# A change to a kernel

A Trainium2 kernel in raw Bass. Each change is traced through the code before it is run; then its result is given, and at the end why.

## The inputs

From the reference program:

~~~python
kernel_name = 'mk_hybrid_d1_jaxref_r4_1c4de5'
~~~

The reference program's inputs, by name, type and shape:

~~~text
L0_attn_a_x: float32 [1, 2048, 512]
L0_attn_a_w_project: float32 [1536, 512]
L0_attn_a_w_out: float32 [512, 512]
L0_attn_b_time_decay: float32 [512]
L0_attn_b_time_first: float32 [512]
L0_attn_b_time_mix_k: float32 [1, 1, 512]
L0_attn_b_time_mix_v: float32 [1, 1, 512]
L0_attn_b_time_mix_r: float32 [1, 1, 512]
L0_attn_b_key_w: float32 [512, 512]
L0_attn_b_value_w: float32 [512, 512]
L0_attn_b_receptance_w: float32 [512, 512]
L0_attn_b_output_w: float32 [512, 512]
L0_ffn_gate_w: float32 [512, 32]
L0_ffn_w_gate: float32 [32, 512, 352]
L0_ffn_w_up: float32 [32, 512, 352]
L0_ffn_w_down: float32 [32, 352, 512]
L0_ffn_sw_gate: float32 [512, 704]
L0_ffn_sw_up: float32 [512, 704]
L0_ffn_sw_down: float32 [704, 512]
~~~

## The kernel

This version passes the check below. Parts that the changes do not touch are left out, as marked.

~~~python
from contextlib import ExitStack
import numpy as np
import concourse.bass as bass
from concourse import mybir
F32 = mybir.dt.float32
F32R = mybir.dt.float32r
BF16 = mybir.dt.bfloat16
I32 = mybir.dt.int32
U32 = mybir.dt.uint32
ALU = mybir.AluOpType
ACT = mybir.ActivationFunctionType
AX = mybir.AxisListType
P = 128
T = 2048
D = 512
KD = D // P
NT = T // P
BT = 4
NB = NT // BT
BW = BT * P
NH = 16
HD = D // NH
# ... lines 23 to 25 left out
class Chain:
    def __init__(self, eng, sem):
        self.eng, self.sem, self.n = eng, sem, 0
    def step(self, instruction):
        instruction.then_inc(self.sem, 1)
        self.n += 1
    def wait(self):
        self.eng.wait_ge(self.sem, self.n)
    def link(self, instruction):
        self.step(instruction)
        self.wait()
class Kernel:
    def __init__(self, nc):
        self.nc, self.sems = nc, []
    def sem(self, name):
        self.sems.append(self.nc.alloc_semaphore(name=name))
        return self.sems[-1]
# ... lines 43 to 46 left out
    def dram(self, name, shape, dt=F32):
        return self.nc.dram_tensor(name, shape, dt, kind="Internal").ap()
def rows(ap):
    return ap.rearrange("(t p) d -> p t d", p=P)
class Norm:
    def __init__(self, k, name, scope, n_blocks=NB):
# ... lines 53 to 58 left out
        self.half = scope.enter_context(nc.sbuf_tensor(f"{name}_half", [P, n_blocks, BT], F32))
# ... lines 60 to 74 left out
    def vector_rstd(self, chain, b):
        v = chain.eng
        v.wait_ge(self.std_ready, b + 1)
        chain.link(v.reciprocal(self.r0[:, b, :], self.std[:, b, :]))
        chain.link(v.tensor_tensor(self.half[:, b, :], self.r0[:, b, :], self.r0[:, b, :], ALU.mult))
        chain.link(v.tensor_tensor(self.half[:, b, :], self.half[:, b, :], self.var[:, b, :], ALU.mult))
        chain.link(v.tensor_scalar(self.half[:, b, :], self.half[:, b, :], -0.5, 1.5, ALU.mult, ALU.add))
        chain.link(v.tensor_tensor(self.rstd[:, b, :], self.r0[:, b, :], self.half[:, b, :], ALU.mult))
    def vector_normalize(self, v, b, t, out, x):
        return v.tensor_scalar(out, x, self.mean_var[:, b, t, 0:1], self.rstd[:, b, t:t + 1],
                               ALU.subtract, ALU.mult)
def make_identity(pool, ident, blank_sem, done_sem):
    pool.memset(ident, 0.0).then_inc(blank_sem, 1)
    pool.wait_ge(blank_sem, 1)
    pool.affine_select(out=ident, in_=ident, compare_op=ALU.not_equal, fill=1.0, base=0,
                       pattern=[[-1, P]], channel_multiplier=1).then_inc(done_sem, 1)
def stage_qkv(k, x, wqkv, ident, values, qk_hi, qk_lo):
    nc = k.nc
    with ExitStack() as s:
        def sb(name, shape, dt=F32):
            return s.enter_context(nc.sbuf_tensor(name, shape, dt))
        x_in = sb("a_x", [P, NT, D])
        xn = sb("a_xn", [P, NT, D])
        xT = sb("a_xT", [P, KD, T])
        w = sb("a_w", [P, KD, 3 * D])
# ... lines 100 to 103 left out
        p_turn = s.enter_context(nc.psum_tensor("a_p_turn", [P, 2, BW], F32))
        p_mm = s.enter_context(nc.psum_tensor("a_p_mm", [P, 4, BW], F32))
# ... lines 106 to 116 left out
        v_ready = k.sem("a_v_ready")
        stored = [k.sem(f"a_stored{i}") for i in range(NS)]
        NQK = 2 * D // P
        PER = NQK + BT
        x_rows = rows(x)
        with nc.Block() as block:
            @block.sync
            def _(sp):
# ... lines 125 to 128 left out
                for b in range(NB):
                    for c in range(NQK):
                        n = b * NQK + c
                        sp.wait_ge(hi_ready, n + 1)
                        sp.dma_start(qk_hi[c * P:(c + 1) * P, b * BW:(b + 1) * BW], hi[:, n % NS, :].bitcast(F32)).then_inc(stored[n % NS], 16)
                        sp.wait_ge(lo_ready, n + 1)
                        sp.dma_start(qk_lo[c * P:(c + 1) * P, b * BW:(b + 1) * BW], lo[:, n % NS, :].bitcast(F32)).then_inc(stored[n % NS], 16)
# ... lines 136 to 138 left out
            def _(pool):
                make_identity(pool, ident, blank, ident_ready)
            @block.scalar
            def _(act):
                norm.scalar_root(act, 0)
                for b in range(NB):
                    if b + 1 < NB:
                        norm.scalar_root(act, b + 1)
                    for i in range(PER):
                        n = b * PER + i
                        act.wait_ge(product, n + 1)
                        if i < NQK:
# ... lines 151 to 153 left out
                            act.activation(hi[:, q % NS, :], p_mm[:, n % 4, :], ACT.Copy).then_inc(hi_ready, 1)
                        else:
                            t = b * BT + i - NQK
                            act.activation(values[:, t, :], p_mm[:, n % 4, :], ACT.Copy).then_inc(v_ready, 1)
            @block.vector
            def _(v):
                chain = Chain(v, steps)
                def front(b):
# ... lines 162 to 166 left out
                    for c in range(KD):
                        n = b * KD + c
                        v.wait_ge(turned, n + 1)
                        v.tensor_copy(xT[:, c, b * BW:(b + 1) * BW], p_turn[:, n % 2, :]).then_inc(xT_ready, 1)
                front(0)
                for b in range(NB):
                    if b + 1 < NB:
                        front(b + 1)
                    for c in range(NQK):
# ... lines 176 to 179 left out
                        v.tensor_tensor(lo[:, q % NS, :], p_mm[:, (b * PER + c) % 4, :], hi[:, q % NS, :].bitcast(F32), ALU.subtract).then_inc(lo_ready, 1)
            @block.tensor
            def _(pe):
                def turn(b):
                    pe.wait_ge(normed, (b + 1) * BT)
                    for c in range(KD):
# ... lines 186 to 188 left out
                        for t in range(BT):
                            m = pe.transpose(p_turn[:, n % 2, t * P:(t + 1) * P], xn[:, b * BT + t, c * P:(c + 1) * P], ident)
# ... lines 191 to 194 left out
                for b in range(NB):
                    pe.wait_ge(xT_ready, (b + 1) * KD)
                    for i in range(PER):
                        if i == 3 and b + 1 < NB:
                            turn(b + 1)
                        n = b * PER + i
                        if n >= 4:
                            f = n - 4
                            fb, fi = f // PER, f % PER
                            if fi < NQK:
                                pe.wait_ge(lo_ready, fb * NQK + fi + 1)
                            else:
                                pe.wait_ge(v_ready, fb * BT + fi - NQK + 1)
                        for c in range(KD):
                            if i < NQK:
                                m = pe.matmul(p_mm[:, n % 4, :], w[:, c, i * P:(i + 1) * P], xT[:, c, b * BW:(b + 1) * BW],
                                              start=(c == 0), stop=(c == KD - 1))
                            else:
                                t = b * BT + i - NQK
                                m = pe.matmul(p_mm[:, n % 4, :], xT[:, c, t * P:(t + 1) * P], w[:, c, 2 * D:3 * D],
                                              start=(c == 0), stop=(c == KD - 1))
                        m.then_inc(product, 1)
def stage_attention(k, ident, values, qk_hi, qk_lo, shift_rows, heads_out):
    nc = k.nc
# ... lines 219 to 272 stand in the diff
        shift_ready = k.sem("b_shift_ready")
        shift_turned = k.sem("b_shift_turned")
        shift_copied = k.sem("b_shift_copied")
        shift_stored = k.sem("b_shift_stored")
        shift_loaded = k.sem("b_shift_loaded")
        cols_ready = k.sem("b_cols_ready")
        probs_ready = k.sem("b_probs_ready")
        probs_free = k.sem("b_probs_free")
        out_free = k.sem("b_out_free")
# ... lines 282 to 306 stand in the diff
                pool.affine_select(out=mask[:], in_=zeros_b[:], compare_op=ALU.is_ge, fill=MASKED,
# ... lines 308 to 389 stand in the diff
                    v.wait_ge(chain_max, n * 2 + 1)
                    v.tensor_copy(shift[:, 0, :].bitcast(F32R), neg_max[:]).then_inc(chain_max, 1)
                    v.wait_ge(chain_max, n * 2 + 2)
# ... lines 393 to 420 stand in the diff
                        head_out(n, NB - 1)
            @block.tensor
            def _(pe):
# ... lines 424 to 489 stand in the diff
                        for m in range(NSTEP - LAG, NSTEP):
                            products(n, i, m)
                        pe.wait_ge(shift_copied, n + 2)
                        turn_out(n, NB - 1)
def stage_attn_out(k, x, wo, ident, heads, resid):
    nc = k.nc
    with ExitStack() as s:
        def sb(name, shape, dt=F32):
            return s.enter_context(nc.sbuf_tensor(name, shape, dt))
        w = sb("c_w", [P, KD, D])
        heads_t = sb("c_heads_t", [P, 2, KD, P])
        p_turn = s.enter_context(nc.psum_tensor("c_p_turn", [P, 2, KD, P], F32))
        p_mm = s.enter_context(nc.psum_tensor("c_p_mm", [P, 2, D], F32))
        x_loaded, w_loaded = k.sem("c_x_loaded"), k.sem("c_w_loaded")
        turned, turned_copied = k.sem("c_turned"), k.sem("c_turned_copied")
        product, added = k.sem("c_product"), k.sem("c_added")
        with nc.Block() as block:
            @block.sync
            def _(sp):
# ... lines 509 to 511 left out
            def _(act):
                for t in range(NT):
# ... lines 514 to 516 left out
                    act.activation(heads_t[:, t % 2, :, :], p_turn[:, t % 2, :, :], ACT.Copy).then_inc(turned_copied, 1)
# ... lines 518 to 524 left out
            def _(pe):
                def turn(t):
                    if t >= 2:
                        pe.wait_ge(turned_copied, t - 1)
                    for c in range(KD):
                        m = pe.transpose(p_turn[:, t % 2, c, :], heads[:, t, c * P:(c + 1) * P], ident)
# ... lines 531 to 542 left out
E = 32
# ... lines 544 to 547 left out
M = 352
# ... lines 549 to 554 left out
MAX_TILES = T * TOPK // P + MIN_TILES * E
# ... lines 556 to 560 left out
ROWS = T + P
UP = KD * 2 * M
WORDS = UP + MC * D
# ... lines 564 to 566 left out
class Dispatch:
    def __init__(self, k, scope, name):
        def sb(what, shape, dt):
            return scope.enter_context(k.nc.sbuf_tensor(f"{name}_{what}", shape, dt))
# ... lines 571 to 578 left out
def stage_router(k, name, ident, resid, gate_w, shared_up, shared_down, xn_rows, acc_rows, disp):
    nc = k.nc
    with ExitStack() as s:
        def sb(what, shape, dt=F32):
            return s.enter_context(nc.sbuf_tensor(f"{name}_{what}", shape, dt))
        xn = sb("xn", [P, 2 * BT, D])
        xT = sb("xT", [P, KD, T])
        wg = sb("wg", [P, KD, E])
        wup = sb("wup", [P, KD, 2, SM])
        wdown = sb("wdown", [P, FULL + 1, D])
        zero_row = sb("zero_row", [P, D])
# ... lines 590 to 594 left out
        down = sb("down", [P, 2, D])
        acc = sb("acc", [P, 2, D])
# ... lines 597 to 648 left out
        def sem(what):
            return k.sem(f"{name}_{what}")
# ... lines 651 to 664 left out
        with nc.Block() as block:
            @block.sync
            def _(sp):
# ... lines 668 to 673 left out
                sp.dma_start(xn_rows[T:ROWS, :], zero_row[:]).then_inc(spare_stored, 16)
                sp.dma_start(acc_rows[T:ROWS, :], zero_row[:]).then_inc(spare_stored, 16)
# ... lines 676 to 686 left out
            def _(pool):
# ... lines 688 to 697 left out
                pool.iota(spare1[:], [[1, 1]], base=T + 1, channel_multiplier=1, allow_small_or_imprecise_dtypes=True).then_inc(consts, 1)
# ... lines 699 to 702 left out
                for b in range(NB):
                    for f in range(NF):
# ... lines 705 to 710 left out
                        pool.tensor_tensor(hidden[0:z, b % 2, f, :], act_gate[0:z, n % NG, :], up[0:z, n % NG, :], ALU.mult).then_inc(hidden_ready, 1)
# ... lines 712 to 718 left out
            def _(act):
                def shared_hidden(b, f):
# ... lines 721 to 727 left out
                    act.activation(up[0:z, n % NG, :], p_mm[0:z, 2 * (n % 2) + 1, :], ACT.Copy).then_inc(up_copied, 1)
# ... lines 729 to 733 left out
                act.activation(score[:], top[:, :, 0:TOPK], ACT.Exp, scale=-1.0).then_inc(exp_ready, 1)
                for b in range(NB):
                    for f in range(NB - 1 if b == 0 else 0, NF):
                        shared_hidden(b, f)
                    for i in range(BT):
# ... lines 739 to 742 left out
                        act.activation(down[:, t % 2, :], p_down[:], ACT.Copy).then_inc(down_copied, 1)
            @block.vector
            def _(v):
# ... lines 746 to 818 left out
                for n, (kk, t) in enumerate(hots):
# ... lines 820 to 822 left out
                    v.tensor_scalar(row_hot[:, r, :], iota_p[:], row_of[:, kk, t:t + 1], None, ALU.is_equal).then_inc(hot_ready, 1)
                    v.tensor_scalar(tile_hot[:, r, 0, :], iota_t[:, 0:TILES], tile_of[:, kk, t:t + 1], token1[:, t:t + 1], ALU.is_equal, ALU.mult).then_inc(hot_ready, 1)
                    v.tensor_scalar(tile_hot[:, r, 1, :], iota_t[:, 0:TILES], tile_of[:, kk, t:t + 1], weight[:, t, kk:kk + 1], ALU.is_equal, ALU.mult).then_inc(hot_ready, 1)
# ... lines 826 to 843 left out
                def multiple_of(out, of, modulus, by, add):
                    scaled, shift = (171.0, 9) if modulus == 3 else (1.0, 1)
# ... lines 846 to 931 left out
def stage_experts(k, name, ident, weights, xn_rows, acc_rows, disp):
    nc = k.nc
    with ExitStack() as s:
        def sb(what, shape, dt=F32):
            return s.enter_context(nc.sbuf_tensor(f"{name}_{what}", shape, dt))
# ... lines 937 to 950 left out
        p_turn = s.enter_context(nc.psum_tensor(f"{name}_p_turn", [P, KD, P], F32))
# ... lines 952 to 955 left out
        def sem(what):
            return k.sem(f"{name}_{what}")
        consts, loaded = sem("consts"), sem("loaded")
# ... lines 959 to 975 left out
        with nc.Block() as block:
            @block.sync
            def _(sp):
                def load(e, at):
                    sp.dma_start(raw[:, bass.ds(at, WORDS)], weights[bass.ds(e, 1), :, :].rearrange("e p w -> (e p) w")).then_inc(loaded, 16)
                for e in range(RAW):
                    load(e, e * WORDS)
                    sp.wait_ge(loaded, (e + 1) * 16)
                with sp.Fori(RAW, E) as e:
                    sp.wait_ge(split_done, number(sp, disp.release[0:1, bass.ds(e, 1)], TILES + MIN_TILES))
                    sp.sem_inc(raw_free, 1)
                    load(e, (e % RAW) * WORDS)
                    sp.wait_ge(loaded, (e + 1) * 16)
                    sp.sem_inc(raw_free, 1)
            @block.gpsimd
            def _(pool):
                def gather(t, i):
                    pool.tensor_copy(ids_in[:, i:i + 1], disp.row_ids[:, bass.ds(t, 1)]).then_inc(ids_in_ready, 1)
                    pool.wait_ge(ids_in_ready, t + 1)
                    pool.sem_inc(gather_order, 1)
                    pool.indirect_dma_start(out=rows_in[:, i, :], out_offset=None, in_=xn_rows,
                                            in_offset=bass.IndirectOffsetOnAxis(ap=ids_in[:, i:i + 1].bitcast(U32), axis=0)).then_inc(gathered[i], 16)
                def add(t, i):
# ... lines 999 to 1001 left out
                    pool.tensor_copy(ids_out[:, i:i + 1], disp.row_ids[:, bass.ds(t, 1)]).then_inc(ids_out_ready, 1)
# ... lines 1003 to 1031 left out
            def _(act):
                def copy_rows(t, i):
                    act.wait_ge(turned, t + 1)
                    act.activation(rows_hi[:, i, :, :], p_turn[:], ACT.Copy).then_inc(rows_hi_ready, 1)
# ... lines 1036 to 1038 left out
                def split_next(t):
# ... lines 1040 to 1042 left out
                    act.wait_ge(loaded, (expert + 1) * 16)
# ... lines 1044 to 1049 left out
                    act.activation(hi[:, bass.ds(place, PIECE)], raw[:, bass.ds(source, PIECE)], ACT.Copy).then_inc(split_hi_ready, 1)
                def copy_hidden(t, i):
                    act.wait_ge(hidden_turned, t + 1)
                    act.activation(hidden_hi[:, i, :, :], p_hid[:], ACT.Copy).then_inc(hidden_hi_ready, 1)
                def scale_y(t, i, n):
                    act.wait_ge(tiles_done, t + 1)
                    act.wait_ge(y_free, t + 1)
                    act.activation(y[:, n, :], p_y[:, i, :], ACT.Copy, scale=disp.row_weights[:, bass.ds(t, 1)]).then_inc(y_ready, 1)
                n_turns = turns(act)
                copy_rows(0, 0)
                act.wait_ge(loaded, 16)
                for piece in range(2):
                    act.activation(hi[:, piece * PIECE:(piece + 1) * PIECE], raw[:, piece * PIECE:(piece + 1) * PIECE], ACT.Copy).then_inc(split_hi_ready, 1)
                copy_rows(1, 1)
                act.wait_ge(loaded, 32)
                act.activation(hi[:, WORDS:WORDS + PIECE], raw[:, WORDS:WORDS + PIECE], ACT.Copy).then_inc(split_hi_ready, 1)
# ... lines 1066 to 1083 left out
            def _(v):
                def rest_of_rows(t, i):
                    v.wait_ge(rows_hi_ready, t + 1)
                    v.tensor_tensor(rows_lo[:, i, :, :], p_turn[:], rows_hi[:, i, :, :].bitcast(F32), ALU.subtract).then_inc(rows_lo_ready, 1)
                def multiply(t, i):
                    v.wait_ge(gate_ready, t + 1)
                    v.wait_ge(products_ready, 2 * t + 2)
                    v.tensor_tensor(hidden[:, i, 0:M], gate[:, i, :], p_up[:, i, 0:M], ALU.mult).then_inc(hidden_ready, 1)
                def rest_of_piece(t):
# ... lines 1093 to 1095 left out
                    v.tensor_tensor(lo[:, bass.ds(place, PIECE)], raw[:, bass.ds(source, PIECE)], hi[:, bass.ds(place, PIECE)].bitcast(F32),
                                    ALU.subtract).then_inc(split_done, 1)
                def rest_of_hidden(t, i):
                    v.wait_ge(hidden_hi_ready, t + 1)
                    v.tensor_tensor(hidden_lo[:, i, :, :], p_hid[:], hidden_hi[:, i, :, :].bitcast(F32), ALU.subtract).then_inc(hidden_lo_ready, 1)
# ... lines 1101 to 1103 left out
                for n, at in enumerate((0, PIECE)):
                    v.wait_ge(split_hi_ready, n + 1)
                    v.tensor_tensor(lo[:, at:at + PIECE], raw[:, at:at + PIECE], hi[:, at:at + PIECE].bitcast(F32), ALU.subtract).then_inc(split_done, 1)
                rest_of_rows(1, 1)
                v.wait_ge(split_hi_ready, FIRST_PIECES)
                v.tensor_tensor(lo[:, WORDS:WORDS + PIECE], raw[:, WORDS:WORDS + PIECE], hi[:, WORDS:WORDS + PIECE].bitcast(F32), ALU.subtract).then_inc(split_done, 1)
# ... lines 1110 to 1177 left out
def stage_rwkv(k, ident, x_rows, mixes, decay, first, w_kvr, w_out, out_rows):
    nc = k.nc
    K_, V_, R_ = range(3)
    with ExitStack() as s:
        def sb(what, shape, dt=F32):
            return s.enter_context(nc.sbuf_tensor(f"r_{what}", shape, dt))
# ... lines 1184 to 1205 left out
        p_turn = s.enter_context(nc.psum_tensor("r_p_turn", [P, 2, BW], F32))
        p_mm = s.enter_context(nc.psum_tensor("r_p_mm", [P, 4, BW], F32))
        p_out = s.enter_context(nc.psum_tensor("r_p_out", [P, 2, D], F32))
        def sem(what):
            return k.sem(f"r_{what}")
# ... lines 1211 to 1221 left out
        with nc.Block() as block:
# ... lines 1223 to 1244 left out
            def _(pool):
                chain = Chain(pool, pool_steps)
                for b in range(NB):
                    kb, vb = kvr[:, K_, b % 2], kvr[:, V_, b % 2]
                    pool.wait_ge(pp_ready, (b + 1) * KD)
                    pool.tensor_tensor(take[:], kb, pp[:, :, 1:BW + 1], ALU.subtract).then_inc(take_exponent, 1)
# ... lines 1251 to 1253 left out
                    pool.tensor_tensor(e2[:], kb, peak[:], ALU.subtract).then_inc(e2_exponent, 1)
                    pool.wait_ge(weights_ready, 2 * (b + 1))
                    pool.wait_ge(copied, b * NPROD + 2 * KD)
                    pool.tensor_tensor(ev[:], take[:], vb, ALU.mult).then_inc(ev_ready, 1)
# ... lines 1258 to 1264 left out
            def _(act):
                def scale_mixes(b, j):
# ... lines 1267 to 1270 left out
                    for c in range(KD):
                        act.activation(mixed[:, n % NMIX, c, :], xT[:, b % 2, c, 1:BW + 1], ACT.Copy,
                                       scale=mix[:, j, c:c + 1]).then_inc(scaled, 1)
                def copy_products(b, j):
                    for c in range(KD):
# ... lines 1276 to 1279 left out
                        act.activation(kvr[:, j, b % 2, c, :], p_mm[:, n % 4, :], ACT.Exp if j == R_ else ACT.Copy,
                                       scale=-1.0 if j == R_ else 1.0).then_inc(copied, 1)
                def weights(b):
                    act.wait_ge(keep_exponent, (b + 1) * KD)
                    act.activation(keep[:], keep[:], ACT.Exp).then_inc(weights_ready, 1)
                    act.wait_ge(take_exponent, b + 1)
                    act.activation(take[:], take[:], ACT.Exp).then_inc(weights_ready, 1)
                def e_weights(b):
                    act.wait_ge(e1_exponent, b + 1)
                    act.activation(e1[:], e1[:], ACT.Exp).then_inc(e_ready, 1)
                    act.wait_ge(e2_exponent, b + 1)
                    for c in range(KD):
                        act.activation(e2[:, c, :], e2[:, c, :], ACT.Exp, bias=u[:, c:c + 1]).then_inc(e_ready, 1)
                norm.scalar_root(act, 0)
                act.wait_ge(vec_loaded, 48)
                act.activation(w[:], w[:], ACT.Exp).then_inc(w_exp, 1)
# ... lines 1296 to 1317 left out
            def _(v):
                chain = Chain(v, steps)
                def front(b):
# ... lines 1321 to 1329 left out
                    for c in range(KD):
                        n = b * KD + c
                        v.wait_ge(turned, n + 1)
                        v.tensor_copy(xT[:, b % 2, c, 1:BW + 1], p_turn[:, n % 2, :]).then_inc(xT_ready, 1)
                def finish_mix(b, j):
                    n = b * 3 + j
                    for c in range(KD):
                        v.wait_ge(scaled, n * KD + c + 1)
                        v.scalar_tensor_tensor(mixed[:, n % NMIX, c, :], xT[:, b % 2, c, 0:BW], mix1[:, j, c:c + 1],
                                               mixed[:, n % NMIX, c, :], ALU.mult, ALU.add).then_inc(mixed_ready, 1)
                def recurrence_1(b):
# ... lines 1341 to 1345 left out
                    else:
                        v.wait_ge(fraction_ready, b)
                        for carry in (pp, aa, bb):
                            chain.step(v.tensor_copy(carry[:, :, 0:1], carry[:, :, BW:BW + 1]))
                    chain.wait()
                    v.wait_ge(copied, b * NPROD + KD)
                    for c in range(KD):
                        v.tensor_tensor_scan(pp[:, c, 1:BW + 1], w[:, c:c + 1].to_broadcast([P, BW]), kb[:, c, :], pp[:, c, 0:1],
# ... lines 1354 to 1359 left out
                    for c in range(KD):
                        v.scalar_tensor_tensor(keep[:, c, :], pp[:, c, 0:BW], w[:, c:c + 1], pp[:, c, 1:BW + 1], ALU.add, ALU.subtract).then_inc(keep_exponent, 1)
                    v.wait_ge(peak_ready, (b + 1) * KD)
                    v.tensor_tensor(e1[:], pp[:, :, 0:BW], peak[:], ALU.subtract).then_inc(e1_exponent, 1)
                def recurrence_2(b):
                    v.wait_ge(weights_ready, 2 * (b + 1))
                    for c in range(KD):
                        v.tensor_tensor_scan(bb[:, c, 1:BW + 1], keep[:, c, :], take[:, c, :], bb[:, c, 0:1], ALU.mult, ALU.add).then_inc(scans_done, 1)
                    v.wait_ge(ev_ready, b + 1)
                    for c in range(KD):
                        v.tensor_tensor_scan(aa[:, c, 1:BW + 1], keep[:, c, :], ev[:, c, :], aa[:, c, 0:1], ALU.mult, ALU.add).then_inc(scans_done, 1)
                def recurrence_3(b):
# ... lines 1372 to 1374 left out
                    chain.link(v.tensor_tensor(peak[:], e1[:], bb[:, :, 0:BW], ALU.mult))
                    chain.link(v.tensor_tensor(peak[:], peak[:], e2[:], ALU.add))
                    v.wait_ge(copied, (b + 1) * NPROD)
                    chain.link(v.scalar_tensor_tensor(peak[:], kvr[:, R_, b % 2], 1.0, peak[:], ALU.add, ALU.mult))
                    chain.link(v.reciprocal(peak[:], peak[:]))
                    v.wait_ge(fraction_ready, b + 1)
                    v.tensor_tensor(kvr[:, R_, b % 2], keep[:], peak[:], ALU.mult).then_inc(y_ready, 1)
                def add_out(b):
                    for t in range(b * BT, (b + 1) * BT):
                        v.wait_ge(out_ready, t + 1)
                        v.wait_ge(x_add_loaded[t % 2], 16 * (t // 2 + 1))
                        v.tensor_tensor(x_add[:, t % 2, :], p_out[:, t % 2, :], x_add[:, t % 2, :], ALU.add).then_inc(out_added, 1)
                front(0)
                v.wait_ge(w_exp, 1)
                chain.step(v.tensor_scalar(w[:], w[:], -1.0, None, ALU.mult))
                chain.step(v.tensor_scalar(mix1[:], mix[:], -1.0, 1.0, ALU.mult, ALU.add))
# ... lines 1391 to 1413 left out
            def _(pe):
                def turn(b):
                    pe.wait_ge(normed, (b + 1) * BT)
                    for c in range(KD):
# ... lines 1418 to 1420 left out
                        for t in range(BT):
                            m = pe.transpose(p_turn[:, n % 2, t * P:(t + 1) * P], xn[:, t, c * P:(c + 1) * P], ident)
# ... lines 1423 to 1433 left out
                def output(b):
                    pe.wait_ge(y_ready, b + 1)
                    for i in range(BT):
# ... lines 1437 to 1439 left out
                        for c in range(KD):
                            m = pe.matmul(p_out[:, t % 2, :], kvr[:, R_, b % 2, c, i * P:(i + 1) * P], wo[:, c, :], start=(c == 0), stop=(c == KD - 1))
# ... lines 1442 to 1457 left out
def lay_ffn(inputs):
    a = {n: np.asarray(inputs["L0_ffn_" + n]) for n in ("gate_w", "w_gate", "w_up", "w_down", "sw_gate", "sw_up", "sw_down")}
    pair = np.stack([a["w_gate"], a["w_up"]], 2)
    pair = pair.reshape(E, KD, P, 2 * M).transpose(0, 2, 1, 3)
    down = np.pad(a["w_down"], ((0, 0), (0, MC * P - M), (0, 0)))
    down = down.reshape(E, MC, P, D).transpose(0, 2, 1, 3).reshape(E, P, MC * D)
    shared = np.stack([a["sw_gate"], a["sw_up"]], 1)
    shared = shared.reshape(KD, P, 2, SM).transpose(1, 0, 2, 3)
    return {
        "gate_w": on_partitions(a["gate_w"]),
        "sup": np.ascontiguousarray(shared),
        "sdown": np.ascontiguousarray(a["sw_down"]),
        "experts": np.ascontiguousarray(np.concatenate([pair.reshape(E, P, UP), down], 2)),
    }
def lay_rwkv(inputs):
    a = {n: np.asarray(inputs["L0_attn_b_" + n]) for n in
         ("time_decay", "time_first", "time_mix_k", "time_mix_v", "time_mix_r", "key_w", "value_w", "receptance_w", "output_w")}
    column = lambda v: v.reshape(KD, P).T
    return {
        "mixes": np.ascontiguousarray(np.stack([column(a["time_mix_" + n]) for n in "kvr"], 1)),
        "decay": np.ascontiguousarray(column(a["time_decay"])),
        "first": np.ascontiguousarray(column(a["time_first"])),
        "wkvr": np.ascontiguousarray(np.stack([on_partitions(a[n].T) for n in ("key_w", "value_w", "receptance_w")], 1)),
        "wout": on_partitions(a["output_w"].T),
    }
OPERANDS = ["x", "w_project", "w_attn_out", "gate_w", "shared_up", "shared_down", "expert_weights",
            "mixes", "decay", "first", "w_kvr", "w_rwkv_out"]
def build(nc, x, w_project, w_attn_out, gate_w, shared_up, shared_down, expert_weights,
          mixes, decay, first, w_kvr, w_rwkv_out, out):
    x2, out2 = x.rearrange("b t d -> (b t) d"), out.rearrange("b t d -> (b t) d")
# ... lines 1488 to 1494 stand in the diff
            with ExitStack() as s:
                disp = Dispatch(k, s, f"disp{n}")
                with ExitStack() as r:
                    resid = r.enter_context(nc.sbuf_tensor(f"resid{n}", [P, NT, D], F32))
                    fill(resid)
                    stage_router(k, f"f{n}", ident, resid, gate_w, shared_up, shared_down, xn_rows, acc_rows, disp)
                    k.end_stage()
                stage_experts(k, f"g{n}", ident, expert_weights, xn_rows, acc_rows, disp)
                k.end_stage()
            return acc_rows[0:T, :]
        def attention(resid):
            with ExitStack() as s:
                values = s.enter_context(nc.sbuf_tensor("values", [P, NT, D], F32))
                stage_qkv(k, x2, w_project, ident, values, qk_hi, qk_lo)
                k.end_stage()
                heads = s.enter_context(nc.sbuf_tensor("heads", [P, NT, D], F32))
                stage_attention(k, ident, values, qk_hi, qk_lo, shift_rows, heads)
                k.end_stage()
                stage_attn_out(k, x2, w_attn_out, ident, heads, resid)
                k.end_stage()
        first_rows = layer(1, attention)
        time_mixed = k.dram("time_mixed", [T, D])
        stage_rwkv(k, ident, first_rows, mixes, decay, first, w_kvr, w_rwkv_out, time_mixed)
# ... lines 1518 to 1532 left out
def kernel(**inputs):
# ... lines 1534 to 1537 left out
    laid_out = {
        "x": x,
        "w_project": on_partitions(np.asarray(inputs["L0_attn_a_w_project"]).T),
        "w_attn_out": on_partitions(np.asarray(inputs["L0_attn_a_w_out"]).T),
# ... lines 1542 to 1555 left out
~~~

## The check

Each version is built for the chip and then run in the instruction-level simulator with its race detector on. The run must end, and the outputs must be finite and agree with the reference within bounds. A version can fail by a data race, a semaphore race, a deadlock, NaN or inf, wrong values, a read of memory that it has not written, or a refusal by the build. The simulator fills memory that was never written with NaN and refuses most reads of bytes that still belong to an earlier tile.

## Change 1, to the kernel above

~~~diff
--- before.py
+++ after.py
@@ -219,54 +219,48 @@
     SCALE = HD ** -0.5
     NPART = 3 * HD
     NROW = NPART + 2
-    HV = 2 * HD + 1
-    KV = 3 * HD
-    UW = 2 * BW
-    units = [(t, u) for t in range(NT) for u in range(-(-(t + 1) * P // UW))]
+    HPAIR = 2
+    NPAIR = NH // HPAIR
+    HV = 2 * HD
+    units = [(t, u, h) for t in range(NT) for u in range(-(-(t + 1) * P // BW)) for h in range(HPAIR)]
     steps = [(j, kt) for j in range(NB) for kt in range((j + 1) * BT)]
     last_step = [m for m, (j, kt) in enumerate(steps) if kt == (j + 1) * BT - 1]
     NU, NSTEP = len(units), len(steps)
-    NPROB, NCOL, NROWB = 8, 2, 2
-    BY_VECTOR = [m for m in range(NSTEP) if m % 4 == 0]
-    BY_POOL = [m for m in range(NSTEP) if m not in BY_VECTOR]
-    LAG = 3
-    assert NSTEP % NPROB == 0 and NSTEP % NCOL == 0 and NU % NROWB == 0
-    FIRST, SPARE = 6, 8
+    NPROB, NCOL, NROWB = 4, 2, 2
+    LAG = 2
+    assert NSTEP % NPROB == 0 and NSTEP % NCOL == 0 and NU % NROWB == 0 and all(m % 2 for m in last_step)
+    FIRST, SPARE = 8, 8
     unit_at = [FIRST + n * (NSTEP - FIRST - SPARE) // NU for n in range(NU)]
     units_of = lambda m: [n for n in range(NU) if unit_at[n] == m]
-    turn_at = {last_step[j] + LAG + 3: j for j in range(NB - 1)}
+    SHIFT_AT = unit_at[NU - 1] + 1
+    turn_at = {last_step[j] + LAG + 4: j for j in range(NB - 1)}
     with ExitStack() as s:
         def sb(name, shape, dt=F32):
             return s.enter_context(nc.sbuf_tensor(name, shape, dt))
-        q_stack = [sb(f"b_q_stack{i}", [P, T], F32R) for i in range(2)]
-        k_stack = [sb(f"b_k_stack{i}", [P, T], F32R) for i in range(2)]
-        v_head = [sb(f"b_v_head{i}", [P, NT, HV], F32R) for i in range(2)]
-        probs = sb("b_probs", [P, NPROB, BW])
-        probs_hi = sb("b_probs_hi", [P, NPROB, BW], F32R)
-        probs_lo = sb("b_probs_lo", [P, NPROB, BW], F32R)
-        head_sum = sb("b_head_sum", [P, BT, HD])
+        q_stack = [[sb(f"b_q_stack{i}{h}", [P, T], F32R) for h in range(HPAIR)] for i in range(2)]
+        k_stack = [[sb(f"b_k_stack{i}{h}", [P, T], F32R) for h in range(HPAIR)] for i in range(2)]
+        v_pair = [sb(f"b_v_pair{i}", [P, NT, HPAIR, HV]) for i in range(2)]
+        probs = sb("b_probs", [P, NPROB, HPAIR, BW])
         mask = sb("b_mask", [P, P], BF16)
         mask_t = sb("b_mask_t", [P, P], BF16)
         ident_b = sb("b_ident", [P, P], BF16)
         zeros_b = sb("b_zeros", [P, P], BF16)
-        part_max = sb("b_part_max", [P, NT, 2])
-        neg_max = sb("b_neg_max", [P, NT])
-        shift = sb("b_shift", [P, 2, NT])
-        shift_t = sb("b_shift_t", [2 * NT, P])
-        out_t = sb("b_out_t", [KV, 2, BW])
-        recip = sb("b_recip", [P, BT, 1])
-        p_rows = s.enter_context(nc.psum_tensor("b_p_rows", [P, NROWB, UW], F32))
-        p_cols = s.enter_context(nc.psum_tensor("b_p_cols", [P, NCOL, BW], F32))
+        part_max = sb("b_part_max", [P, HPAIR * NT, BT])
+        neg_max = sb("b_neg_max", [P, HPAIR * NT])
+        NSHIFT = HPAIR * NT
+        shift = sb("b_shift", [P, P // NSHIFT, NSHIFT])
+        shift_t = sb("b_shift_t", [2 * HPAIR * NT, P])
+        out_t = sb("b_out_t", [P, 2, BW])
+        recip = sb("b_recip", [P, BT, HPAIR, 1])
+        p_rows = s.enter_context(nc.psum_tensor("b_p_rows", [P, NROWB, BW], F32))
+        p_cols = s.enter_context(nc.psum_tensor("b_p_cols", [P, NCOL, HPAIR, BW], F32))
         p_out = s.enter_context(nc.psum_tensor("b_p_out", [P, BW], F32))
         p_turn = s.enter_context(nc.psum_tensor("b_p_turn", [P, BW], F32))
-        turned_out = p_turn[:, 0:BT * KV].rearrange("p (t c) -> p t c", t=BT)
-        turned_shift = p_turn[0:2 * NT, BT * KV:BT * KV + P]
+        turned_out = p_turn[:].rearrange("p (t h c) -> p t h c", t=BT, h=HPAIR)
         blank = k.sem("b_blank")
         const = k.sem("b_const_ready")
         loaded = [k.sem(f"b_stack_loaded{i}") for i in range(2)]
-        v_hi_ready, v_head_ready = k.sem("b_v_hi_ready"), k.sem("b_v_head_ready")
-        vector_lo_ready, pool_lo_ready = k.sem("b_vector_lo_ready"), k.sem("b_pool_lo_ready")
-        summed = k.sem("b_summed")
+        v_ready = k.sem("b_v_ready")
         rows_ready = k.sem("b_rows_ready")
         rows_free = k.sem("b_rows_free")
         chain_max = k.sem("b_max_steps")
@@ -282,25 +276,23 @@
         out_turned = k.sem("b_out_turned")
         turned_free = k.sem("b_turned_free")
         recip_ready = k.sem("b_recip_ready")
-        LOADED = 6 * 16
+        LOADED = HPAIR * 6 * 16
+        SHIFTED = HPAIR * 16
         def width(m):
             j, kt = steps[m]
             return BW - max(kt - j * BT, 0) * P
-        def take_low_probs(eng, n, m, ready):
-            q, w = m % NPROB, width(m)
-            eng.wait_ge(probs_ready, n * NSTEP + m + 1)
-            eng.tensor_tensor(probs_lo[:, q, 0:w], probs[:, q, 0:w], probs_hi[:, q, 0:w].bitcast(F32),
-                              ALU.subtract).then_inc(ready, 1)
         with nc.Block() as block:
             @block.gpsimd
             def _(pool):
                 chain = Chain(pool, blank)
                 for i in range(2):
-                    chain.link(pool.memset(k_stack[i][NPART:P, :].bitcast(F32), 1.0))
-                chain.link(pool.memset(out_t[:], 0.0))
+                    for h in range(HPAIR):
+                        chain.link(pool.memset(k_stack[i][h][NPART:P, :].bitcast(F32), 1.0))
+                    chain.link(pool.memset(v_pair[i][:], 0.0))
+                chain.link(pool.memset(shift[:], 0.0))
                 chain.link(pool.memset(zeros_b[:], 0.0))
                 for i in range(2):
-                    pool.memset(v_head[i][:, :, 2 * HD:HV].bitcast(F32), 1.0).then_inc(const, 1)
+                    pool.memset(v_pair[i][:, :, :, HD:HD + 1], 1.0).then_inc(const, 1)
                 pool.memset(part_max[:], LOWEST).then_inc(const, 1)
                 pool.affine_select(out=ident_b[:], in_=zeros_b[:], compare_op=ALU.not_equal, fill=1.0,
                                    base=0, pattern=[[-1, P]], channel_multiplier=1).then_inc(const, 1)
@@ -308,82 +300,74 @@
                                    base=0, pattern=[[-1, P]], channel_multiplier=1).then_inc(const, 1)
                 pool.affine_select(out=mask_t[:], in_=zeros_b[:], compare_op=ALU.is_ge, fill=MASKED,
                                    base=0, pattern=[[1, P]], channel_multiplier=-1).then_inc(const, 1)
-                def take_low_values(n, i):
-                    pool.wait_ge(v_hi_ready, n + 1)
-                    pool.tensor_tensor(v_head[i][:, :, HD:2 * HD], values[:, :, bass.ds((n % NH) * HD, HD)],
-                                       v_head[i][:, :, 0:HD].bitcast(F32), ALU.subtract).then_inc(v_head_ready, 1)
-                take_low_values(0, 0)
-                with pool.Fori(0, NH // 2) as r:
+                def take_values(n, i):
+                    own = values[:, :, bass.ds((n % NPAIR) * HPAIR * HD, HPAIR * HD)]
+                    pool.tensor_copy(v_pair[i][:, :, :, 0:HD], own.rearrange("p t (h d) -> p t h d", h=HPAIR)).then_inc(v_ready, 1)
+                take_values(0, 0)
+                with pool.Fori(0, NPAIR // 2) as r:
                     for i in range(2):
                         n = r * 2 + i
-                        for m in range(NSTEP):
-                            if m in BY_POOL:
-                                take_low_probs(pool, n, m, pool_lo_ready)
-                            if m == NPROB:
-                                take_low_values(n + 1, 1 - i)
+                        pool.wait_ge(probs_free, n * NSTEP + NPROB)
+                        take_values(n + 1, 1 - i)
             N_CONST = 6
             @block.sync
             def _(sp):
-                def load_stacks(head, i):
-                    for part, (q, kk) in enumerate(((qk_hi, qk_hi), (qk_hi, qk_lo), (qk_lo, qk_hi))):
-                        dst = slice(part * HD, (part + 1) * HD)
-                        sp.dma_start(q_stack[i][dst, :].bitcast(F32), q[bass.ds(head * HD, HD), :]).then_inc(loaded[i], 16)
-                        sp.dma_start(k_stack[i][dst, :].bitcast(F32), kk[bass.ds(head * HD + D, HD), :]).then_inc(loaded[i], 16)
+                def load_stacks(pair, i):
+                    for h in range(HPAIR):
+                        for part, (q, kk) in enumerate(((qk_hi, qk_hi), (qk_hi, qk_lo), (qk_lo, qk_hi))):
+                            dst = slice(part * HD, (part + 1) * HD)
+                            sp.dma_start(q_stack[i][h][dst, :].bitcast(F32), q[bass.ds(pair * HPAIR * HD + h * HD, HD), :]).then_inc(loaded[i], 16)
+                            sp.dma_start(k_stack[i][h][dst, :].bitcast(F32), kk[bass.ds(pair * HPAIR * HD + h * HD + D, HD), :]).then_inc(loaded[i], 16)
                 def move_shift(n, i):
                     sp.wait_ge(shift_copied, n + 1)
                     sp.dma_start(shift_rows.rearrange("a (t c) -> (a t) c", c=P), shift_t[:]).then_inc(shift_stored, 16)
                     sp.wait_ge(shift_stored, (n + 1) * 16)
-                    sp.dma_start(q_stack[i][NPART:NROW, :].bitcast(F32), shift_rows).then_inc(shift_loaded, 16)
-                    sp.wait_ge(shift_loaded, (n + 1) * 16)
+                    for h in range(HPAIR):
+                        sp.dma_start(q_stack[i][h][NPART:NROW, :].bitcast(F32), shift_rows[:, h * T:(h + 1) * T]).then_inc(shift_loaded, 16)
+                    sp.wait_ge(shift_loaded, (n + 1) * SHIFTED)
                 load_stacks(0, 0)
                 load_stacks(1, 1)
                 move_shift(0, 0)
-                with sp.Fori(0, NH // 2) as r:
+                with sp.Fori(0, NPAIR // 2) as r:
                     for i in range(2):
                         n = r * 2 + i
                         move_shift(n + 1, 1 - i)
                         sp.wait_ge(probs_free, (n + 1) * NSTEP + NPROB)
-                        load_stacks((n + 2) % NH, i)
+                        load_stacks((n + 2) % NPAIR, i)
                 for i in range(2):
-                    sp.wait_ge(loaded[i], (NH // 2 + 1) * LOADED)
+                    sp.wait_ge(loaded[i], (NPAIR // 2 + 1) * LOADED)
             @block.scalar
             def _(act):
                 act.wait_ge(const, N_CONST)
-                def take_values(n, i):
-                    act.activation(v_head[i][:, :, 0:HD], values[:, :, bass.ds((n % NH) * HD, HD)], ACT.Copy).then_inc(v_hi_ready, 1)
                 def copy_shift(n):
                     act.wait_ge(shift_turned, n + 1)
-                    act.activation(shift_t[:], turned_shift, ACT.Copy).then_inc(shift_copied, 1)
+                    act.activation(shift_t[:], p_turn[0:2 * NSHIFT, 0:P], ACT.Copy).then_inc(shift_copied, 1)
                 def copy_out(n, j):
                     act.wait_ge(probs_free, n * NSTEP + last_step[j] + 1 + NPROB)
-                    act.activation(out_t[0:HV, j % 2, :], p_out[0:HV, :], ACT.Copy).then_inc(out_free, 1)
+                    act.activation(out_t[:, j % 2, :], p_out[:], ACT.Copy).then_inc(out_free, 1)
                 act.sem_inc(out_free, 1)
-                take_values(0, 0)
                 copy_shift(0)
-                with act.Fori(0, NH // 2) as r:
+                with act.Fori(0, NPAIR // 2) as r:
                     for i in range(2):
                         n = r * 2 + i
                         for m in range(NSTEP):
-                            if m - LAG - 1 in last_step:
-                                copy_out(n, last_step.index(m - LAG - 1))
                             q, w = m % NPROB, width(m)
                             act.wait_ge(cols_ready, n * NSTEP + m + 1)
                             act.wait_ge(probs_free, n * NSTEP + m + 1)
-                            act.activation(probs[:, q, 0:w], p_cols[:, m % NCOL, 0:w], ACT.Exp, scale=SCALE)
-                            act.activation(probs_hi[:, q, 0:w], p_cols[:, m % NCOL, 0:w], ACT.Exp, scale=SCALE).then_inc(probs_ready, 1)
-                            if m == NPROB - 1:
-                                take_values(n + 1, 1 - i)
-                            if m == NSTEP - 2:
+                            act.activation(probs[:, q, :, 0:w], p_cols[:, m % NCOL, :, 0:w], ACT.Exp, scale=SCALE).then_inc(probs_ready, 1)
+                            if m - LAG in last_step:
+                                copy_out(n, last_step.index(m - LAG))
+                            if m == SHIFT_AT + 3:
                                 copy_shift(n + 1)
                         copy_out(n, NB - 1)
             @block.vector
             def _(v):
                 v.wait_ge(const, N_CONST)
                 def reduce_unit(n, u):
-                    t, half = units[u]
-                    w = min((t + 1) * P - half * UW, UW)
+                    t, c, h = units[u]
+                    w = min((t + 1) * P - c * BW, BW)
                     v.wait_ge(rows_ready, n * NU + u + 1)
-                    v.tensor_reduce(part_max[:, t, half:half + 1], p_rows[:, u % NROWB, 0:w], AX.X, ALU.max).then_inc(rows_free, 1)
+                    v.tensor_reduce(part_max[:, h * NT + t, c:c + 1], p_rows[:, u % NROWB, 0:w], AX.X, ALU.max).then_inc(rows_free, 1)
                 def head_shift(n):
                     v.wait_ge(rows_free, (n + 1) * NU + NROWB)
                     v.tensor_reduce(neg_max[:], part_max[:], AX.X, ALU.max, negate=True).then_inc(chain_max, 1)
@@ -393,28 +377,23 @@
                     v.tensor_tensor(shift[:, 1, :], neg_max[:], shift[:, 0, :], ALU.subtract).then_inc(shift_ready, 1)
                 def head_out(n, j):
                     v.wait_ge(out_turned, n * NB + j + 1)
-                    v.reciprocal(recip[:], turned_out[:, :, 2 * HD:HV]).then_inc(recip_ready, 1)
-                    v.tensor_copy(head_sum[:], turned_out[:, :, HD:2 * HD]).then_inc(summed, 1)
-                    v.wait_ge(summed, (n * NB + j) * 2 + 1)
-                    v.tensor_tensor(head_sum[:], head_sum[:], turned_out[:, :, 0:HD], ALU.add).then_inc(summed, 1)
-                    v.wait_ge(summed, (n * NB + j) * 2 + 2)
+                    v.reciprocal(recip[:], turned_out[:, :, :, HD:HD + 1]).then_inc(recip_ready, 1)
                     v.wait_ge(recip_ready, n * NB + j + 1)
-                    v.tensor_tensor(heads_out[:, j * BT:(j + 1) * BT, bass.ds(n * HD, HD)], head_sum[:],
-                                    recip[:].to_broadcast([P, BT, HD]), ALU.mult).then_inc(turned_free, 1)
+                    own = heads_out[:, j * BT:(j + 1) * BT, bass.ds(n * HPAIR * HD, HPAIR * HD)]
+                    v.tensor_tensor(own.rearrange("p t (h d) -> p t h d", h=HPAIR), turned_out[:, :, :, 0:HD],
+                                    recip[:].to_broadcast([P, BT, HPAIR, HD]), ALU.mult).then_inc(turned_free, 1)
                 v.sem_inc(rows_free, NROWB)
                 v.sem_inc(turned_free, 1)
                 for u in range(NU):
                     reduce_unit(0, u)
                 head_shift(0)
-                with v.Fori(0, NH // 2) as r:
+                with v.Fori(0, NPAIR // 2) as r:
                     for i in range(2):
                         n = r * 2 + i
                         for m in range(NSTEP):
                             for u in units_of(m):
                                 reduce_unit(n + 1, u)
-                            if m in BY_VECTOR:
-                                take_low_probs(v, n, m, vector_lo_ready)
-                            if m == unit_at[NU - 1] + 1:
+                            if m == SHIFT_AT:
                                 head_shift(n + 1)
                             if m in turn_at:
                                 head_out(n, turn_at[m])
@@ -424,66 +403,65 @@
                 pe.wait_ge(const, N_CONST)
                 pe.sem_inc(probs_free, NPROB)
                 def rows_unit(n, i, u):
-                    t, half = units[u]
-                    w = min((t + 1) * P - half * UW, UW)
+                    t, c, h = units[u]
+                    w = min((t + 1) * P - c * BW, BW)
                     pe.wait_ge(rows_free, n * NU + u + 1)
-                    for c in range(0, w, BW):
-                        cw = min(BW, w - c)
-                        diagonal = half * UW + c + cw == (t + 1) * P
-                        mm = pe.matmul(p_rows[:, u % NROWB, c:c + cw], q_stack[i][0:NPART, t * P:(t + 1) * P],
-                                       k_stack[i][0:NPART, half * UW + c:half * UW + c + cw], start=True, stop=not diagonal)
-                        if diagonal:
-                            mm = pe.matmul(p_rows[:, u % NROWB, c + cw - P:c + cw], ident_b[:], mask[:], start=False, stop=True)
+                    diagonal = c * BW + w == (t + 1) * P
+                    mm = pe.matmul(p_rows[:, u % NROWB, 0:w], q_stack[i][h][0:NPART, t * P:(t + 1) * P],
+                                   k_stack[i][h][0:NPART, c * BW:c * BW + w], start=True, stop=not diagonal)
+                    if diagonal:
+                        mm = pe.matmul(p_rows[:, u % NROWB, w - P:w], ident_b[:], mask[:], start=False, stop=True)
                     mm.then_inc(rows_ready, 1)
                 def turn_shift(n):
                     pe.wait_ge(shift_ready, n + 1)
                     pe.wait_ge(turned_free, 1 if isinstance(n, int) else n * NB)
-                    pe.transpose(turned_shift, shift[:].rearrange("p a t -> p (a t)"), ident).then_inc(shift_turned, 1)
+                    pe.transpose(p_turn[:, 0:P], shift[:].rearrange("p a t -> p (a t)"), ident).then_inc(shift_turned, 1)
                 def scores(n, i, m):
                     j, kt = steps[m]
                     d = max(kt - j * BT, 0) * P
                     if m >= NCOL:
                         pe.wait_ge(probs_ready, n * NSTEP + m - NCOL + 1)
-                    mm = pe.matmul(p_cols[:, m % NCOL, 0:BW - d], k_stack[i][0:NROW, kt * P:(kt + 1) * P],
-                                   q_stack[i][0:NROW, j * BW + d:(j + 1) * BW], start=True, stop=kt < j * BT)
-                    if kt >= j * BT:
-                        mm = pe.matmul(p_cols[:, m % NCOL, 0:P], ident_b[:], mask_t[:], start=False, stop=True)
+                    for h in range(HPAIR):
+                        mm = pe.matmul(p_cols[:, m % NCOL, h, 0:BW - d], k_stack[i][h][0:NROW, kt * P:(kt + 1) * P],
+                                       q_stack[i][h][0:NROW, j * BW + d:(j + 1) * BW], start=True, stop=kt < j * BT)
+                        if kt >= j * BT:
+                            mm = pe.matmul(p_cols[:, m % NCOL, h, 0:P], ident_b[:], mask_t[:], start=False, stop=True)
                     mm.then_inc(cols_ready, 1)
                 def products(n, i, m):
                     j, kt = steps[m]
                     d = max(kt - j * BT, 0) * P
                     if kt == 0:
                         pe.wait_ge(out_free, n * NB + j + 1)
-                    by, ready = (BY_VECTOR, vector_lo_ready) if m in BY_VECTOR else (BY_POOL, pool_lo_ready)
-                    pe.wait_ge(ready, n * len(by) + by.index(m) + 1)
-                    for part in (probs_hi, probs_lo):
-                        mm = pe.matmul(p_out[0:HV, d:BW], v_head[i][:, kt, :], part[:, m % NPROB, 0:BW - d],
-                                       start=(kt == 0 and part is probs_hi), stop=(m in last_step and part is probs_lo))
+                    pe.wait_ge(probs_ready, n * NSTEP + m + 1)
+                    for h in range(HPAIR):
+                        mm = pe.matmul(p_out[h * HV:(h + 1) * HV, d:BW], v_pair[i][:, kt, h, :], probs[:, m % NPROB, h, 0:BW - d],
+                                       start=(kt == 0), stop=(m in last_step))
                     mm.then_inc(probs_free, 1)
                 def turn_out(n, j):
                     pe.wait_ge(out_free, n * NB + j + 2)
                     pe.wait_ge(turned_free, n * NB + j + 1)
                     for t in range(BT):
-                        mm = pe.transpose(turned_out[:, t, :], out_t[:, j % 2, t * P:(t + 1) * P], ident[0:KV, 0:KV])
+                        mm = pe.transpose(p_turn[:, t * P:(t + 1) * P], out_t[:, j % 2, t * P:(t + 1) * P], ident)
                     mm.then_inc(out_turned, 1)
                 pe.wait_ge(loaded[0], LOADED)
                 for u in range(NU):
                     rows_unit(0, 0, u)
                 turn_shift(0)
-                with pe.Fori(0, NH // 2) as r:
+                with pe.Fori(0, NPAIR // 2) as r:
                     for i in range(2):
                         n = r * 2 + i
-                        pe.wait_ge(shift_loaded, (n + 1) * 16)
-                        pe.wait_ge(v_head_ready, n + 1)
+                        pe.wait_ge(shift_loaded, (n + 1) * SHIFTED)
+                        pe.wait_ge(v_ready, n + 1)
                         for m in range(NSTEP):
                             scores(n, i, m)
                             if m == FIRST:
                                 pe.wait_ge(loaded[1 - i], (r + 1 + i) * LOADED)
                             for u in units_of(m):
                                 rows_unit(n + 1, 1 - i, u)
-                            if m >= LAG:
+                            if m % 2 == 1 and m >= LAG + 1:
+                                products(n, i, m - LAG - 1)
                                 products(n, i, m - LAG)
-                            if m == NSTEP - 3:
+                            if m == SHIFT_AT + 2:
                                 turn_shift(n + 1)
                             if m in turn_at:
                                 turn_out(n, turn_at[m])
@@ -1488,7 +1466,7 @@
     with ExitStack() as ctx:
         k = Kernel(nc)
         qk_hi, qk_lo = k.dram("qk_hi", [2 * D, T]), k.dram("qk_lo", [2 * D, T])
-        shift_rows = k.dram("shift_rows", [2, T])
+        shift_rows = k.dram("shift_rows", [2, 2 * T])
         ident = ctx.enter_context(nc.sbuf_tensor("ident", [P, P], F32))[:]
         def layer(n, fill):
             xn_rows, acc_rows = k.dram(f"xn_rows{n}", [ROWS, D]), k.dram(f"acc_rows{n}", [ROWS, D])
~~~

### Trace

1. Inventory, in diff order.
 - Constants: heads go in pairs (`HPAIR = 2`, `NPAIR = 8`, `HV = 64`), 512-wide units with h, `NPROB` 4, `LAG` 2, `FIRST` 8, new `SHIFT_AT`, `turn_at`.
 - Buffers: four q and four k stacks, F32 `v_pair`, one `probs`, padded `shift`, full `out_t`, and new PSUM shapes.
 - Semaphores: `v_ready` replaces the hi/lo set; `LOADED` and `SHIFTED` are new counts.
 - Pool: new memsets and `take_values` behind `probs_free`.
 - Sync: per-h loads and shift rows.
 - Scalar: one Exp, moved `copy_out` and `copy_shift`.
 - Vector: new `reduce_unit` and `head_out` indices.
 - Tensor: per-h matmuls, products in pairs, shift and output turns sharing `p_turn`.
 - DRAM: `shift_rows` becomes [2, 4096].

2. Schedule numbers. Chunks per t are 1,2,3,4 in groups of four, so 40, times h gives NU = 80. NSTEP = 4+8+12+16 = 40. `last_step` = [3, 11, 23, 39], all odd. 40%4, 40%2 and 80%2 are 0, so the assertion holds. `unit_at` runs from 8 to 8+1896//80 = 31; `SHIFT_AT` = 32. `turn_at` = {9:0, 17:1, 29:2}.

3. Space. PSUM: `p_rows` 2 banks, `p_cols` 4, `p_out` 1, `p_turn` 1, in all 8 of 8. SBUF: stacks 65536, `v_pair` 16384, `probs` 16384, four bf16 tiles 1024, `part_max` 512, `neg_max` 128, `shift` 512, `shift_t` 512, `out_t` 4096, `recip` 32, a sum of 105120. With `resid`, `values`, `heads` at 98304 and `ident` at 512 the total is 203936. The Trainium skill (SBUF page) leaves about 208 KiB, so about 8,900 bytes remain for `Dispatch`. Its shapes are left out; row-id and weight tables of one column per tile are small. No overflow is shown.

4. Are all bytes written before first read? `v_pair` is zeroed with `chain.link`, then column 32 gets ones, then `take_values` fills 0:32; columns 33..63 stay zero. Const increments are 2+1+1+2 = 6, matching `N_CONST`. `shift` [P,4,32] is zeroed before `const`; the transpose reads all 128 columns, and rows 0..63 of the result are the hi and lo parts. k rows 96:128 are ones and q rows 96:98 come from the shift DMA. `part_max` starts at LOWEST for unused chunks. `out_t` is wholly written by `copy_out`, because products write `p_out` partitions 0:64 and 64:128. Everything read has a writer.

5. Does the second `start=True` in the `p_out` bank clear the first group's bits? h=0 covers quadrants 0 and 1, h=1 covers 2 and 3. The Trainium skill (PSUM page) says the clear covers the bank times the quadrants written, so the groups are independent. At kt=0 the width is 512, so every column is started. `mm.then_inc` sits on the h=1 matmul only; matmuls complete in program order by the TensorE page. This closes.

6. Product order. At odd m from 3: m=3 gives products 0,1; m=5 gives 2,3; m=39 gives 36,37; the tail gives 38,39. Each step is issued once. `probs` slot m%4: scalar waits `probs_free` n*40+m+1 with 4 preloaded, hence product m-4 complete. Scores(m) needs probs(m-2), which needs product m-6; by then products up to at least m-4 are issued. No cycle.

7. `p_cols` slot reuse across heads: scores 0 and 1 have no wait. Products 38 and 39 of the previous head waited for `probs_ready` of (n+1)*40, so both reads are over. Scalar reads two banks in one instruction, neither being written then; product writes go to another bank.

8. `p_out` evacuation: scalar after probs 5 waits `probs_free` n*40+8, product 3, issued at m=5. Product 4 at m=7 has kt=0 and waits `out_free` n*4+2, which is that copy (one preloaded). Middle: copy at 13 waits product 11, product 12 comes at m=15. Scores 6 and 7 need only probs 4 and 5, already past. Last: the copy after the loop waits product 39. `out_t` slot reuse: copy_out(n,2) waits product 23, behind turn_out(n,0) at m=9; copy_out(n,0) follows turn_out(n-1,2) at m=29. Ordered.

9. `p_turn` is now shared in the same columns. Can `turn_shift` overwrite an unread output? At m=34 with argument n+1 it waits `turned_free` (n+1)*4; one is preloaded, so head_out(n,0..2) are done. turn_out(n,3) follows `pe.wait_ge(shift_copied, n + 2)`, so scalar's copy is done. For head 0, turn_out(0,0) follows `shift_loaded` 32, which sync issues after `shift_copied`. No collision.

10. Could the shift handoff deadlock? Tensor issues the last unit at m=31; vector reduces it and runs `head_shift` at 32; tensor turns at 34 after scores 34; scalar copies at 35 after probs 35, which needs scores 35 issued after the turn. Vector's head_out at 29 waits for a turn at tensor m=29, needing `out_free` from scalar's m=25 copy. Of the units at m=30 only the last waits for that vector step to finish, and then for the reduction of the unit two before it. It moves.

11. `shift` rewrite: head_shift(n+2) follows head_out(n,3), whose `out_turned` comes after turn_shift(n+1) on the tensor queue.

12. DMA. `LOADED` = 2*6*16 = 192. Each side gets 1+4 loads, and the final wait is 5*192. Tensor's waits: head 0 uses 192 on side 0, i=0 needs (r+1)*192, i=1 needs (r+2)*192, issued after head 2r. Shift: (n+1)*32 with two DMAs. `(a t) c` gives 64 rows, with t index h*16+t matching `part_max` and the slice `h * T`. The DRAM rewrite follows the waited load.

13. `v_pair[1-i]` rewrite: pool waits `probs_free` n*40+4, so all products through head n-1 are done. First trip is met by the preload; the last writes side 0 while head 7 reads side 1. Tensor waits `v_ready` n+1.

14. Operands. `head_out` has one PSUM tensor input per instruction, three free dimensions, and a [P,4,2,32] broadcast of `recip`; the turned columns are h*64+c with the sum at 32. Write offset n*64 ends at 511. Pool touches SBUF only. Products are F32 with F32, so dropping the hi/lo split loses no precision. Removed names have no remaining printed user.

15. Weighing: no fault is found in the printed lines. The riskiest access is `turn_shift` writing `p_turn[:, 0:P]`, closed by the `turned_free` and `shift_copied` waits. Residual doubt lies in the unseen `Dispatch` size and in column-tiled F32 matmuls. The forecast is a pass.

Verdict before the run: it passes the check (chance of passing: 82 in 100).

### Result

The version passed the check. It also gave the right result on a Trainium2 chip.

## Why change 1 passed

A near version failed with a data race:

~~~text
RaceCondition: Serialization hazard (Pool instruction with Q7 core 0 writing SBUF partitions 96-111 then Pool instruction with Q7 core 6 writing SBUF partitions 96-111): the earlier instruction is Pool instruction #9 and engine Pool is only synchronized with Pool instructions through #7 when the current instruction issues; two Q7 cores both reading, or both writing, the same 16 SBUF partitions at the same time can corrupt data and hang the Pool engine (seen on trn2 hardware). Make the Pool engine wait for the earlier instruction's completion before it issues the current one.
Earlier instruction:
[cut]
~~~

From that version to this one:

~~~diff
--- before.py
+++ after.py
@@ -248,5 +248,6 @@
         part_max = sb("b_part_max", [P, HPAIR * NT, BT])
         neg_max = sb("b_neg_max", [P, HPAIR * NT])
-        shift = sb("b_shift", [P, 2, HPAIR * NT])
+        NSHIFT = HPAIR * NT
+        shift = sb("b_shift", [P, P // NSHIFT, NSHIFT])
         shift_t = sb("b_shift_t", [2 * HPAIR * NT, P])
         out_t = sb("b_out_t", [P, 2, BW])
@@ -257,5 +258,4 @@
         p_turn = s.enter_context(nc.psum_tensor("b_p_turn", [P, BW], F32))
         turned_out = p_turn[:].rearrange("p (t h c) -> p t h c", t=BT, h=HPAIR)
-        turned_shift = p_turn[0:2 * HPAIR * NT, 0:P]
         blank = k.sem("b_blank")
         const = k.sem("b_const_ready")
@@ -288,6 +288,7 @@
                 for i in range(2):
                     for h in range(HPAIR):
-                        chain.step(pool.memset(k_stack[i][h][NPART:P, :].bitcast(F32), 1.0))
-                    chain.step(pool.memset(v_pair[i][:], 0.0))
+                        chain.link(pool.memset(k_stack[i][h][NPART:P, :].bitcast(F32), 1.0))
+                    chain.link(pool.memset(v_pair[i][:], 0.0))
+                chain.link(pool.memset(shift[:], 0.0))
                 chain.link(pool.memset(zeros_b[:], 0.0))
                 for i in range(2):
@@ -341,5 +342,5 @@
                 def copy_shift(n):
                     act.wait_ge(shift_turned, n + 1)
-                    act.activation(shift_t[:], turned_shift, ACT.Copy).then_inc(shift_copied, 1)
+                    act.activation(shift_t[:], p_turn[0:2 * NSHIFT, 0:P], ACT.Copy).then_inc(shift_copied, 1)
                 def copy_out(n, j):
                     act.wait_ge(probs_free, n * NSTEP + last_step[j] + 1 + NPROB)
@@ -415,5 +416,5 @@
                     pe.wait_ge(shift_ready, n + 1)
                     pe.wait_ge(turned_free, 1 if isinstance(n, int) else n * NB)
-                    pe.transpose(turned_shift, shift[:].rearrange("p a t -> p (a t)"), ident).then_inc(shift_turned, 1)
+                    pe.transpose(p_turn[:, 0:P], shift[:].rearrange("p a t -> p (a t)"), ident).then_inc(shift_turned, 1)
                 def scores(n, i, m):
                     j, kt = steps[m]
~~~

The fragile place is the Pool set-up run. `k_stack[i][h][NPART:P, :]` starts at partition 96, so Q7 core 0 writes partitions 96-111. `v_pair[i][:]` starts at 0, so core 6 writes those same partitions. The buffers differ; the hazard is two cores on one group of 16 partitions. The deciding rule comes from the message: Pool must wait for the earlier instruction's completion. The Trainium skill (GPSIMD page) supports half of it: consecutive Pool instructions are no barrier between cores.

The near version used `chain.step` for both memsets, which increments without waiting. Its message has core 0, then core 6, on partitions 96-111, with Pool synchronized only through #7 when #9 was the earlier instruction. The pair is likely the second `k_stack` memset and the first `v_pair` memset; the message names no buffers. Here each is `chain.link`, so `self.wait()` holds Pool until the write has landed, also when the second trip returns to `k_stack`. Later Pool operands in this stage start at partition 0, so their core map stays the same. The kernel before the change likewise had `chain.link(pool.memset(k_stack[i][NPART:P, :]...))`. The near version's other differences, the padded `shift` and the full transpose output, are not tied to the message; what they alone change is not run.

The trace in hindsight. No step decided the real risk. Step 4 quotes "zeroed with `chain.link`" only for write-before-read and never compares start partitions 96 and 0 across Q7 cores. Step 15 is false in "The riskiest access is `turn_shift`": the near version's failure was in the Pool memsets. Step 7 is false for one product in "Products 38 and 39 of the previous head waited for `probs_ready` of (n+1)*40": with n the previous head, product 38 waits n*40+39 and only product 39 waits (n+1)*40; the conclusion stands. Step 3 guessed that the left-out `Dispatch` tables are "small"; the build settles that they fit. The pass also settles the doubt over column-tiled F32 matmuls. The sums 105120 and 203936, NU = 80 and the 5 loads per side recount correctly.

To carry over. When a change adds Pool memsets beside ones that start at another partition, map each operand's Q7 cores from its own start partition, and look for a completion wait between any two that reach the same 16 partitions through different cores, even in different buffers.
